# A change to a kernel

A Trainium2 kernel in Tile for eight cores. Each change is traced through the code before it is run; then its result is given, and at the end why.

## The inputs

From the reference program:

~~~python
kernel_name = 'mk_perceiver_d1_seqx_r2_4b3488'
~~~

The reference program's inputs, by name, type and shape, before any split over the cores:

~~~text
x: bfloat16 [32, 64, 512]
ctx_1024: bfloat16 [32, 1601, 512]
L0_xattn_w_sim: bfloat16 [1536]
L0_xattn_b_sim: bfloat16 [1]
L0_xattn_W_qv: bfloat16 [2048, 512]
L0_xattn_b_qv: bfloat16 [512]
L0_attn_Wq: bfloat16 [512, 512]
L0_attn_bq: bfloat16 [512]
L0_attn_Wk: bfloat16 [512, 512]
L0_attn_bk: bfloat16 [512]
L0_attn_Wv: bfloat16 [512, 512]
L0_attn_bv: bfloat16 [512]
L0_attn_Wm: bfloat16 [512, 512]
L0_attn_bm: bfloat16 [512]
L0_ffn_w_router: bfloat16 [8, 512]
L0_ffn_w1_stack: bfloat16 [8, 512, 512]
L0_ffn_w2_stack: bfloat16 [8, 512, 512]
L0_ffn_ws1: bfloat16 [1024, 512]
L0_ffn_ws2: bfloat16 [512, 1024]
~~~

## The kernel

This version passes the check below. Lines that stand in the diff are not repeated here, as marked.

~~~python
from contextlib import ExitStack
from concourse import mybir
import concourse.bass as bass
from concourse.masks import make_identity
BF = mybir.dt.bfloat16
F32 = mybir.dt.float32
A = mybir.AluOpType
AF = mybir.ActivationFunctionType
AX = mybir.AxisListType
G8 = [list(range(8))]
C8 = ("core_a", "core_b", "hbm")
def input_shard_spec():
    return {
        "x": (C8, None, None),
        "ctx_1024": (C8, None, None),
        "L0_ffn_w1_stack": (C8, None, None),
        "L0_ffn_w2_stack": (C8, None, None),
        "L0_ffn_ws1": (C8, None),
        "L0_ffn_ws2": (None, C8),
    }
class K:
    def b1(k, shape):
        return k.wk.tile(shape, BF, name="b1k", bufs=6)
    def b2(k, shape):
        return k.wk.tile(shape, BF, name="b2k", bufs=3)
def allgather(tc, every, mine):
    with tc.collective(replica_groups=G8, shared_outs=[every], sems=1) as cc:
        (recv,) = cc.sems
        inc = cc.remote_dma_broadcast_einops(every, mine, remote_sem=recv, repeat="R p f -> S p R f")
        cc.wait_inc(recv, inc, acquire=[every])
def ln_stats(nc, k, src):
    st = k.wk.tile([128, 6], F32, name="ln_st", bufs=2)
    mv = k.wk.tile([128, 2], F32, name="ln_mv", bufs=2)
    rs = k.wk.tile([128, 1], F32, name="ln_rs", bufs=2)
    nc.vector.bn_stats(out=st[:], in_=src)
    nc.vector.bn_aggr(out=mv[:], in_=st[:])
    nc.scalar.activation(rs[:], mv[:, 1:2], AF.Ln, bias=k.eps[:])
    nc.scalar.activation(rs[:], rs[:], AF.Exp, scale=-0.5)
    return mv, rs
def layernorm(nc, k, src, dst):
    mv, rs = ln_stats(nc, k, src)
    nc.vector.tensor_scalar(out=dst, in0=src, scalar1=mv[:, 0:1], scalar2=rs[:], op0=A.subtract, op1=A.mult)
    return mv, rs
def transpose4(nc, k, src, dst, eng):
    tp = k.ps.tile([128, 8, 128], BF, name="tp", bufs=2)
    for d in range(4):
        nc.tensor.transpose(tp[:, d, :], src[:, d * 128:(d + 1) * 128], k.idb[:])
    if eng == "v":
        nc.vector.tensor_copy(out=dst, in_=tp[:, 0:4, :])
    else:
        nc.scalar.copy(out=dst, in_=tp[:, 0:4, :])
def bank(k, i, dt=F32):
# ... lines 53 to 296 stand in the diff
    g = k.wk.tile([128, 8], F32, name="gg", bufs=2)
    gs = k.wk.tile([128, 1], F32, name="gs", bufs=2)
# ... lines 299 to 314 stand in the diff
                lhsT = k.rs[:, e * 4 + fb, cb * 128:cb * 128 + 128]
            else:
                lhsT = k.r1[:, e, cb * 512 + fb * 128:cb * 512 + fb * 128 + 128]
            nc.tensor.matmul(p[:, fb * 128:fb * 128 + 128], lhsT, s.hT[:, cb, :], start=(cb == 0), stop=(cb == 3))
    r = k.b1([128, 4, 128])
    nc.scalar.activation(r[:], p[:].rearrange("p (f t) -> p f t", f=4), AF.Relu)
    if kind == "s":
        u = k.ar.tile([128, 4, 128], BF, name="us%d%d" % (P, e), offset=O_US + (P * 2 + e) * 1024)
        nc.vector.tensor_tensor(out=u[:], in0=r[:], in1=r[:], op=A.mult)
    else:
        v = k.b1([128, 4, 128])
        nc.vector.tensor_tensor(out=v[:], in0=r[:], in1=s.G[:, e, :].unsqueeze(1).to_broadcast([128, 4, 128]), op=A.mult)
        u = k.ar.tile([128, 4, 128], BF, name="u%d%d" % (P, e), offset=O_U + (P * 8 + e) * 1024)
        nc.vector.tensor_tensor(out=u[:], in0=r[:], in1=v[:], op=A.mult)
    return u
def mm2_rhs(k, kind, e, fb, lo, hi):
    if kind == "s":
        return k.rs[:, e * 4 + fb, 512 + lo:512 + hi]
    return k.r2[:, e, fb * 512 + lo:fb * 512 + hi]
def emit_out(tc, nc, k, P, o, lo, hi):
    n = hi - lo
    s = k.st[P]
    ob = k.wk.tile([128, n], BF, name="o%d%d" % (P, lo))
    nc.vector.tensor_tensor(out=ob[:], in0=o, in1=s.x2[:, lo:hi], op=A.add)
    every = k.ar.tile([128, 8, n], BF, name="ev%d%d" % (P, lo), offset=O_WA + P * 8192 + lo * 16)
    allgather(tc, every[:], ob[:])
    for b in range(2):
        nc.sync.dma_start(out=k.out[:, :, :].rearrange("(r q b) i d -> q b i r d", q=2, b=2)[P, b][:, :, lo:hi], in_=every[64 * b:64 * b + 64])
O_C = (0, 13312, 26624, 39936)
O_CT = (53248, 66560, 79872, 53248)
O_OWN = 79872
O_WQV = 93184
O_WA = 109568
O_RS = 0
O_R2 = 16384
# ... lines 350 to 355 stand in the diff
    k.out = outs[0]
    with ExitStack() as es:
        wk = k.wk = es.enter_context(tc.tile_pool(name="wk", bufs=1))
        ar = k.ar = es.enter_context(tc.tile_pool(name="ar", bufs=1))
        k.ps = es.enter_context(tc.tile_pool(name="ps", bufs=1, space=bass.MemoryType.PSUM))
# ... lines 361 to 368 stand in the diff
        nc.vector.memset(k.eps[:], 1e-5)
        k.idf = wk.tile([128, 128], F32, name="idf")
        nc.gpsimd.tensor_copy(out=k.idf[:], in_=k.idb[:])
        k.onf = wk.tile([128, 128], F32, name="onf")
# ... lines 373 to 382 stand in the diff
            src = ins["ctx_1024"][b, 0:1536, :].rearrange("(p n) d -> p n d", p=128)
            if ha:
                nc.gpsimd.memset(c[64:128, 12, :], 0.0)
                nc.sync.dma_start(out=c[:, 6:12, :], in_=src[:, 6:12, :])
# ... lines 387 to 418 stand in the diff
        k.mask = wk.tile([128, 256], BF, name="mask")
        nc.gpsimd.memset(k.mask[:], 0.0)
# ... lines 421 to 478 stand in the diff
~~~

## The check

Each version is built for the chip and then run in the instruction-level simulator with its race detector on. The run must end, and the outputs must be finite and agree with the reference within bounds. A version can fail by a data race, a semaphore race, a deadlock, NaN or inf, wrong values, a read of memory that it has not written, or a refusal by the build. The simulator fills memory that was never written with NaN and refuses most reads of bytes that still belong to an earlier tile. Tile gives a tile its slot at its first write; tiles of one tag take their slots in the order in which the code first writes them, while other ready work may be reordered; a deadlock over slots is found when the kernel is built. The race detector takes semaphore waits and drains, with what follows from them, as order. Queue order serves between TensorE's matmuls and transposes, except in the row-tile case below; on another engine it does not order a compute instruction's write after an earlier compute instruction's read, whatever the distance. It also counts as data races, when nothing orders them, two engines on one PSUM bank and 32-partition quadrant, reads included; two matmuls from different row tiles of one tiling mode into one bank and quadrant; and two Pool instructions in which different Q7 cores both read or both write the same 16 partitions, the cores being counted from each operand's start partition. A wait on an engine's compute instruction covers its earlier compute instructions. Most reads of SBUF or PSUM bytes last written under another tensor's name are refused, padding included.

## Change 1, to the kernel above

~~~diff
--- before.py
+++ after.py
@@ -53,244 +53,276 @@
     return k.ps.tile([128, 512], F32, name="s%d" % i, bufs=1)
 def acc(k):
     return k.ps.tile([128, 512], F32, name="acc", bufs=2)
-def own_weights(nc, k, own, send):
-    jobs = []
-    for cb in range(4):
-        jobs.append((own[:, 4096 + cb * 128: 4096 + cb * 128 + 128], cb * 128))
-    for cb in range(4):
-        jobs.append((own[:, 4608 + cb * 128: 4608 + cb * 128 + 128], 512 + cb * 128))
-    for cb in range(4):
-        for fb in range(4):
-            jobs.append((own[:, fb * 512 + cb * 128: fb * 512 + cb * 128 + 128], 1024 + cb * 512 + fb * 128))
-    for fb in range(4):
-        for db in range(4):
-            jobs.append((own[:, 2048 + db * 512 + fb * 128: 2048 + db * 512 + fb * 128 + 128], 3072 + fb * 512 + db * 128))
-    for g in range(5):
-        tp = k.ps.tile([128, 8, 128], BF, name="tp", bufs=2)
-        for j in range(8):
-            nc.tensor.transpose(tp[:, j, :], jobs[g * 8 + j][0], k.idb[:])
-        d0 = jobs[g * 8][1]
-        nc.scalar.copy(out=send[:, d0:d0 + 1024].rearrange("p (a b) -> p a b", a=8), in_=tp[:])
-def stage1_pre(nc, k, P):
+OWN_JOBS = (
+    [(4096 + cb * 128, cb * 128) for cb in range(4)]
+    + [(4608 + cb * 128, 512 + cb * 128) for cb in range(4)]
+    + [(fb * 512 + cb * 128, 1024 + cb * 512 + fb * 128) for cb in range(4) for fb in range(4)]
+    + [(2048 + db * 512 + fb * 128, 3072 + fb * 512 + db * 128) for fb in range(4) for db in range(4)]
+)
+def own_group(nc, k, g):
+    tp = k.ps.tile([128, 8, 128], BF, name="tp", bufs=2)
+    for j in range(8):
+        o, _ = OWN_JOBS[g * 8 + j]
+        nc.tensor.transpose(tp[:, j, :], k.own[:, o:o + 128], k.idb[:])
+    d0 = OWN_JOBS[g * 8][1]
+    nc.scalar.copy(out=k.send[:, d0:d0 + 1024].rearrange("p (a b) -> p a b", a=8), in_=tp[:])
+def s1_ln(nc, k, P):
     s = k.st[P]
     s.h = k.wk.tile([128, 512], BF, name="h", bufs=2)
     s.mv, s.rs = layernorm(nc, k, k.x[:, P, :], s.h[:])
-    h3 = k.b1([128, 512])
-    nc.vector.tensor_tensor(out=h3[:], in0=s.h[:], in1=k.wsim[:, 1024:1536], op=A.mult)
-    nc.vector.tensor_tensor(out=h3[:], in0=h3[:], in1=k.wsim[:, 512:1024], op=A.add)
+def s1_xT(nc, k, P):
+    s = k.st[P]
+    s.xT = k.b1([128, 4, 128])
+    transpose4(nc, k, k.x[:, P, :], s.xT[:], "s")
+def s1_hT(nc, k, P):
+    s = k.st[P]
+    s.ft = k.wk.tile([128, 16, 128], BF, name="ft", bufs=2)
+    transpose4(nc, k, s.h, s.ft[:, 0:4, :], "s")
+def s1_h3(nc, k, P):
+    s = k.st[P]
+    s.h3 = k.b1([128, 512])
+    nc.vector.tensor_tensor(out=s.h3[:], in0=s.h[:], in1=k.wsim[:, 1024:1536], op=A.mult)
+    nc.vector.tensor_tensor(out=s.h3[:], in0=s.h3[:], in1=k.wsim[:, 512:1024], op=A.add)
+def s1_c1(nc, k, P):
+    s = k.st[P]
     s.c1 = k.wk.tile([128, 1], F32, name="c1", bufs=2)
     junk = k.b1([128, 512])
     nc.vector.scalar_tensor_tensor(out=junk[:], in0=s.h[:], scalar=1.0, in1=k.wsim[:, 0:512], op0=A.mult, op1=A.mult, accum_out=s.c1[:])
+def s1_w3(nc, k, P):
+    s = k.st[P]
     s.w3 = k.wk.tile([128, 16, 128], BF, name="w3", bufs=2)
     for q in range(2):
         tp = k.ps.tile([128, 8, 128], BF, name="tp", bufs=2)
         for j in range(8):
             kk = q * 8 + j
-            src = h3[:, (kk // 2) * 64:(kk // 2) * 64 + 64].rearrange("p (d two) -> p two d", two=2)[:, kk % 2, :]
+            src = s.h3[:, (kk // 2) * 64:(kk // 2) * 64 + 64].rearrange("p (d two) -> p two d", two=2)[:, kk % 2, :]
             for J in range(4):
                 nc.tensor.transpose(tp[32 * J:32 * J + 32, j, :], src, k.idb[:], tile_position=(0, 32 * J))
-        if q:
-            nc.vector.tensor_copy(out=s.w3[:, 8:16, :], in_=tp[:])
-        else:
-            nc.scalar.copy(out=s.w3[:, 0:8, :], in_=tp[:])
-    s.ft = k.wk.tile([128, 16, 128], BF, name="ft", bufs=2)
-    transpose4(nc, k, s.h, s.ft[:, 0:4, :], "v")
-def stage1_x(nc, k, P):
-    s = k.st[P]
-    xT = k.b1([128, 4, 128])
-    transpose4(nc, k, k.x[:, P, :], xT[:], "s")
-    if P == 0:
-        cs = acc(k)
-        for f in range(4):
-            nc.tensor.matmul(cs[:], k.onb[:], k.wqv[:, f, :], start=(f == 0), stop=(f == 3))
-        k.cs = k.wk.tile([128, 512], F32, name="cs")
-        nc.scalar.copy(out=k.cs[:], in_=cs[:])
+        nc.scalar.copy(out=s.w3[:, q * 8:q * 8 + 8, :], in_=tp[:])
+def s1_cs(nc, k):
+    cs = acc(k)
+    for f in range(4):
+        nc.tensor.matmul(cs[:], k.onb[:], k.wqv[:, f, :], start=(f == 0), stop=(f == 3))
+    k.cs = k.wk.tile([128, 512], F32, name="cs")
+    nc.scalar.copy(out=k.cs[:], in_=cs[:])
+def s1_zx(nc, k, P):
+    s = k.st[P]
     zx = acc(k)
     for f in range(4):
-        nc.tensor.matmul(zx[:], xT[:, f, :], k.wqv[:, f, :], start=(f == 0), stop=(f == 3))
+        nc.tensor.matmul(zx[:], s.xT[:, f, :], k.wqv[:, f, :], start=(f == 0), stop=(f == 3))
     s.xb = k.wk.tile([128, 512], F32, name="xb", bufs=2)
-    nc.vector.tensor_tensor(out=s.xb[:], in0=k.x[:, P, :], in1=k.bqv[:], op=A.add)
+    nc.gpsimd.tensor_tensor(out=s.xb[:], in0=k.x[:, P, :], in1=k.bqv[:], op=A.add)
     nm = k.wk.tile([128, 1], F32, name="nm", bufs=2)
     nc.vector.tensor_scalar(out=nm[:], in0=s.mv[:, 0:1], scalar1=s.rs[:], scalar2=-1.0, op0=A.mult, op1=A.mult)
     nc.vector.scalar_tensor_tensor(out=s.xb[:], in0=zx[:], scalar=s.rs[:], in1=s.xb[:], op0=A.mult, op1=A.add)
     nc.vector.scalar_tensor_tensor(out=s.xb[:], in0=k.cs[:], scalar=nm[:], in1=s.xb[:], op0=A.mult, op1=A.add)
 JN = (416, 416, 385, 384)
 NR = ((0, 6), (6, 13))
-def ctx_transpose(nc, k, b, ha):
+def s1_ct(nc, k, b, ha):
     lo, hi = NR[ha]
     nc.vector.transpose(out=k.ct[b][:, lo:hi, :].rearrange("p a b -> p (a b)").bitcast(F32), in_=k.c[b][:, lo:hi, :].rearrange("p a b -> p (a b)").bitcast(F32))
-def stage1(nc, k, P):
-    s = k.st[P]
-    cs = [k.c[2 * P], k.c[2 * P + 1]]
+def s1_S(nc, k, P, ha):
+    s = k.st[P]
     cts = [k.ct[2 * P], k.ct[2 * P + 1]]
-    S = [bank(k, J) for J in range(4)]
-    for ha in range(2):
-        lo = NR[ha][0]
-        for b in range(2):
-            ctx_transpose(nc, k, 2 * P + b, ha)
-        for kk in range(16):
-            for J in range(4):
-                hi = NR[ha][1] - (1 if ha and J == 3 else 0)
-                for b in range(2):
-                    mv = cts[b][32 * J:32 * J + 32, lo:hi, :].rearrange("p n (d j two) -> p n d j two", d=8, two=2)[:, :, kk // 2, :, kk % 2]
-                    nc.tensor.matmul(S[J][64 * b:64 * b + 64, lo * 32:hi * 32], s.w3[32 * J:32 * J + 32, kk, 64 * b:64 * b + 64], mv,
-                                     start=(kk == 0), stop=(kk == 15), tile_position=(32 * J, 64 * b))
+    if ha == 0:
+        s.S = [bank(k, J) for J in range(4)]
+    lo = NR[ha][0]
+    for kk in range(16):
+        for J in range(4):
+            hi = NR[ha][1] - (1 if ha and J == 3 else 0)
+            for b in range(2):
+                mv = cts[b][32 * J:32 * J + 32, lo:hi, :].rearrange("p n (d j two) -> p n d j two", d=8, two=2)[:, :, kk // 2, :, kk % 2]
+                nc.tensor.matmul(s.S[J][64 * b:64 * b + 64, lo * 32:hi * 32], s.w3[32 * J:32 * J + 32, kk, 64 * b:64 * b + 64], mv,
+                                 start=(kk == 0), stop=(kk == 15), tile_position=(32 * J, 64 * b))
+def s1_max(nc, k, P):
+    s = k.st[P]
     m4 = k.wk.tile([128, 4], F32, name="m4", bufs=2)
     for J in range(4):
-        nc.vector.tensor_reduce(out=m4[:, J:J + 1], in_=S[J][:, 0:JN[J]], axis=AX.X, op=A.max)
-    mx = k.wk.tile([128, 2], F32, name="mx", bufs=2)
-    nc.vector.tensor_reduce(out=mx[:, 0:1], in_=m4[:], axis=AX.X, op=A.max)
-    nc.vector.tensor_scalar(out=mx[:, 1:2], in0=mx[:, 0:1], scalar1=-1.0, scalar2=None, op0=A.mult)
-    Pm = k.wk.tile([128, 13, 4, 32], BF, name="Pm", bufs=1)
-    s4 = k.wk.tile([128, 4], F32, name="s4", bufs=2)
+        nc.vector.tensor_reduce(out=m4[:, J:J + 1], in_=s.S[J][:, 0:JN[J]], axis=AX.X, op=A.max)
+    s.mx = k.wk.tile([128, 2], F32, name="mx", bufs=2)
+    nc.vector.tensor_reduce(out=s.mx[:, 0:1], in_=m4[:], axis=AX.X, op=A.max)
+    nc.vector.tensor_scalar(out=s.mx[:, 1:2], in0=s.mx[:, 0:1], scalar1=-1.0, scalar2=None, op0=A.mult)
+def s1_exp(nc, k, P):
+    s = k.st[P]
+    s.Pm = k.wk.tile([128, 13, 4, 32], BF, name="Pm", bufs=1)
+    s.s5 = k.wk.tile([128, 5], F32, name="s5", bufs=2)
     for J in range(4):
-        n = JN[J] // 32
-        if J == 2:
-            nc.scalar.activation(Pm[:, 0:12, J, :], S[J][:, 0:384].rearrange("p (n j) -> p n j", j=32), AF.Exp, bias=mx[:, 1:2], accum_out=s4[:, J:J + 1])
-            e1 = k.wk.tile([128, 1], F32, name="e1", bufs=2)
-            nc.scalar.activation(e1[:], S[J][:, 384:385], AF.Exp, bias=mx[:, 1:2])
-            nc.vector.tensor_copy(out=Pm[:, 12, 2, 0:1], in_=e1[:])
-        else:
-            nc.scalar.activation(Pm[:, 0:n, J, :], S[J][:, 0:n * 32].rearrange("p (n j) -> p n j", j=32), AF.Exp, bias=mx[:, 1:2], accum_out=s4[:, J:J + 1])
+        n = (13, 13, 12, 12)[J]
+        nc.scalar.activation(s.Pm[:, 0:n, J, :], s.S[J][:, 0:n * 32].rearrange("p (n j) -> p n j", j=32), AF.Exp, bias=s.mx[:, 1:2], accum_out=s.s5[:, J:J + 1])
+    nc.scalar.activation(s.s5[:, 4:5], s.S[2][:, 384:385], AF.Exp, bias=s.mx[:, 1:2])
+def s1_pn(nc, k, P):
+    s = k.st[P]
+    nc.vector.tensor_copy(out=s.Pm[:, 12, 2, 0:1], in_=s.s5[:, 4:5])
     sm = k.wk.tile([128, 1], F32, name="sm", bufs=2)
-    nc.vector.tensor_reduce(out=sm[:], in_=s4[:], axis=AX.X, op=A.add)
-    nc.vector.tensor_tensor(out=sm[:], in0=sm[:], in1=e1[:], op=A.add)
+    nc.vector.tensor_reduce(out=sm[:], in_=s.s5[:], axis=AX.X, op=A.add)
     nc.vector.reciprocal(out=sm[:], in_=sm[:])
-    Pf = Pm[:].rearrange("p n j i -> p (n j i)")
-    nc.vector.tensor_scalar(out=Pf[:, 0:1601], in0=Pf[:, 0:1601], scalar1=sm[:], scalar2=None, op0=A.mult)
-    PT = k.wk.tile([128, 13, 128], BF, name="PT", bufs=1)
+    s.Pf = s.Pm[:].rearrange("p n j i -> p (n j i)")
+    nc.vector.tensor_scalar(out=s.Pf[:, 0:1601], in0=s.Pf[:, 0:1601], scalar1=sm[:], scalar2=None, op0=A.mult)
+def s1_PT(nc, k, P):
+    s = k.st[P]
+    s.PT = k.wk.tile([128, 13, 128], BF, name="PT", bufs=1)
     tp = k.ps.tile([128, 8, 128], BF, name="tp", bufs=2)
     for n in range(8):
-        nc.tensor.transpose(tp[:, n, :], Pf[:, n * 128:n * 128 + 128], k.idb[:])
-    nc.vector.tensor_copy(out=PT[:, 0:8, :], in_=tp[:])
+        nc.tensor.transpose(tp[:, n, :], s.Pf[:, n * 128:n * 128 + 128], k.idb[:])
+    nc.vector.tensor_copy(out=s.PT[:, 0:8, :], in_=tp[:])
     tp = k.ps.tile([128, 8, 128], BF, name="tp", bufs=2)
     for n in range(8, 12):
-        nc.tensor.transpose(tp[:, n - 8, :], Pf[:, n * 128:n * 128 + 128], k.idb[:])
-    nc.tensor.transpose(tp[0:65, 4, :], Pf[:, 1536:1601], k.idb[:])
-    nc.scalar.copy(out=PT[:, 8:12, :], in_=tp[:, 0:4, :])
-    nc.scalar.copy(out=PT[0:65, 12, :], in_=tp[0:65, 4, :])
+        nc.tensor.transpose(tp[:, n - 8, :], s.Pf[:, n * 128:n * 128 + 128], k.idb[:])
+    nc.tensor.transpose(tp[0:65, 4, :], s.Pf[:, 1536:1601], k.idb[:])
+    nc.scalar.copy(out=s.PT[:, 8:12, :], in_=tp[:, 0:4, :])
+    nc.scalar.copy(out=s.PT[0:65, 12, :], in_=tp[0:65, 4, :])
+def s1_hq(nc, k, P):
+    s = k.st[P]
+    cs = [k.c[2 * P], k.c[2 * P + 1]]
     hq = acc(k)
     for d in range(4):
         for b in range(2):
             for n in range(13):
                 kp = 128 if n < 12 else 65
-                nc.tensor.matmul(hq[:, d * 128 + b * 64:d * 128 + b * 64 + 64], cs[b][0:kp, n, d * 128:d * 128 + 128], PT[0:kp, n, b * 64:b * 64 + 64],
+                nc.tensor.matmul(hq[:, d * 128 + b * 64:d * 128 + b * 64 + 64], cs[b][0:kp, n, d * 128:d * 128 + 128], s.PT[0:kp, n, b * 64:b * 64 + 64],
                                  start=(n == 0), stop=(n == 12))
     nc.scalar.copy(out=s.ft[:, 4:8, :], in_=hq[:].rearrange("p (d t) -> p d t", d=4))
     nc.vector.tensor_tensor(out=s.ft[:, 8:12, :], in0=s.ft[:, 0:4, :], in1=s.ft[:, 4:8, :], op=A.mult)
-    L = k.wk.tile([128, 1], F32, name="L", bufs=2)
-    nc.vector.tensor_tensor(out=L[:], in0=mx[:, 0:1], in1=s.c1[:], op=A.add)
+def s1_b1(nc, k, P):
+    s = k.st[P]
+    s.L = k.wk.tile([128, 1], F32, name="L", bufs=2)
+    nc.vector.tensor_tensor(out=s.L[:], in0=s.mx[:, 0:1], in1=s.c1[:], op=A.add)
     dg = k.wk.tile([128, 128], F32, name="dg", bufs=2)
-    nc.vector.tensor_scalar(out=dg[:], in0=k.idf[:], scalar1=L[:], scalar2=None, op0=A.mult)
+    nc.vector.tensor_scalar(out=dg[:], in0=k.idf[:], scalar1=s.L[:], scalar2=None, op0=A.mult)
     lb = acc(k)
     nc.tensor.matmul(lb[:, 0:128], k.onf[:], dg[:], start=True, stop=True)
     bm = k.wk.tile([128, 2], F32, name="bmx", bufs=2)
-    nc.vector.tensor_reduce(out=bm[:], in_=lb[:, 0:128].rearrange("p (b i) -> p b i", b=2), axis=AX.X, op=A.max)
-    nc.vector.tensor_scalar(out=bm[:], in0=bm[:], scalar1=-1.0, scalar2=None, op0=A.mult)
-    Be = k.wk.tile([128, 2], BF, name="Be", bufs=2)
-    nc.vector.memset(Be[:], 0.0)
-    nc.scalar.activation(Be[0:64, 0:1], L[0:64, :], AF.Exp, bias=bm[0:64, 0:1])
-    nc.scalar.activation(Be[64:128, 1:2], L[64:128, :], AF.Exp, bias=bm[64:128, 1:2])
+    nc.vector.tensor_reduce(out=bm[:], in_=lb[:, 0:128].rearrange("p (b i) -> p b i", b=2), axis=AX.X, op=A.max, negate=True)
+    s.Be = k.wk.tile([128, 2], BF, name="Be", bufs=2)
+    nc.vector.memset(s.Be[:], 0.0)
+    nc.scalar.activation(s.Be[0:64, 0:1], s.L[0:64, :], AF.Exp, bias=bm[0:64, 0:1])
+    nc.scalar.activation(s.Be[64:128, 1:2], s.L[64:128, :], AF.Exp, bias=bm[64:128, 1:2])
+def s1_b2(nc, k, P):
+    s = k.st[P]
     hc = acc(k)
     for d in range(4):
-        nc.tensor.matmul(hc[:, d * 2:d * 2 + 2], s.h[:, d * 128:d * 128 + 128], Be[:], start=True, stop=True)
-    nc.tensor.matmul(hc[:, 8:10], k.onb[:], Be[:], start=True, stop=True)
+        nc.tensor.matmul(hc[:, d * 2:d * 2 + 2], s.h[:, d * 128:d * 128 + 128], s.Be[:], start=True, stop=True)
+    nc.tensor.matmul(hc[:, 8:10], k.onb[:], s.Be[:], start=True, stop=True)
     rb = k.wk.tile([128, 2], F32, name="rb", bufs=2)
     nc.vector.reciprocal(out=rb[:], in_=hc[:, 8:10])
     hcs = k.wk.tile([128, 4, 2], F32, name="hcs", bufs=2)
     nc.vector.tensor_tensor(out=hcs[:], in0=hc[:, 0:8].rearrange("p (d b) -> p d b", b=2), in1=rb[:].unsqueeze(1).to_broadcast([128, 4, 2]), op=A.mult)
     nc.vector.tensor_tensor(out=s.ft[:, 12:16, :].rearrange("p d (b i) -> p d b i", b=2), in0=s.ft[:, 0:4, :].rearrange("p d (b i) -> p d b i", b=2),
                             in1=hcs[:].unsqueeze(3).to_broadcast([128, 4, 2, 64]), op=A.mult)
+def s1_z(nc, k, P):
+    s = k.st[P]
     z = acc(k)
     for n, f in enumerate([12, 13, 14, 15, 4, 5, 6, 7, 8, 9, 10, 11]):
         nc.tensor.matmul(z[:], s.ft[:, f, :], k.wqv[:, f, :], start=(n == 0), stop=(n == 11))
     s.x1 = s.xb
     nc.vector.tensor_tensor(out=s.x1[:], in0=z[:], in1=s.xb[:], op=A.add)
-def stage2(nc, k, P):
-    s = k.st[P]
-    h = k.b1([128, 512])
-    layernorm(nc, k, s.x1[:], h[:])
+def s2_ln(nc, k, P):
+    s = k.st[P]
+    s.h2 = k.b1([128, 512])
+    layernorm(nc, k, s.x1[:], s.h2[:])
+def s2_hT(nc, k, P):
+    s = k.st[P]
+    s.h2T = k.b1([128, 4, 128])
+    transpose4(nc, k, s.h2, s.h2T[:], "s")
     s.x1b = s.x1
     nc.vector.tensor_tensor(out=s.x1b[:], in0=s.x1[:], in1=k.bm[:], op=A.add)
-    hT = k.b1([128, 4, 128])
-    transpose4(nc, k, h, hT[:], "s")
-    qkT = k.b2([128, 2, 4, 128])
+def s2_qk(nc, k, P):
+    s = k.st[P]
+    s.qkT = k.b2([128, 2, 4, 128])
     for w in range(2):
         q = acc(k)
         for ob in range(4):
             for cb in range(4):
-                nc.tensor.matmul(q[:, ob * 128:ob * 128 + 128], k.wa[:, w, cb, ob * 128:ob * 128 + 128], hT[:, cb, :], start=(cb == 0), stop=(cb == 3))
-        nc.vector.tensor_tensor(out=qkT[:, w], in0=q[:].rearrange("p (o t) -> p o t", o=4), in1=k.bT[:, w * 4:w * 4 + 4].unsqueeze(2).to_broadcast([128, 4, 128]), op=A.add)
+                nc.tensor.matmul(q[:, ob * 128:ob * 128 + 128], k.wa[:, w, cb, ob * 128:ob * 128 + 128], s.h2T[:, cb, :], start=(cb == 0), stop=(cb == 3))
+        nc.vector.tensor_tensor(out=s.qkT[:, w], in0=q[:].rearrange("p (o t) -> p o t", o=4), in1=k.bT[:, w * 4:w * 4 + 4].unsqueeze(2).to_broadcast([128, 4, 128]), op=A.add)
+def s2_v(nc, k, P):
+    s = k.st[P]
     v = acc(k)
     for b in range(2):
         for cb in range(4):
             for h2 in range(2):
-                nc.tensor.matmul(v[64 * h2:64 * h2 + 64, b * 256:b * 256 + 256], hT[:, cb, b * 64:b * 64 + 64],
+                nc.tensor.matmul(v[64 * h2:64 * h2 + 64, b * 256:b * 256 + 256], s.h2T[:, cb, b * 64:b * 64 + 64],
                                  k.wa[:, 2, cb, :].rearrange("p (hp two d) -> p hp two d", two=2, d=32)[:, :, h2, :],
                                  start=(cb == 0), stop=(cb == 3), tile_position=(0, 64 * h2))
-    V = k.wk.tile([128, 2, 8, 33], BF, name="V", bufs=2)
-    nc.vector.memset(V[:, :, :, 32:33], 1.0)
-    nc.vector.tensor_tensor(out=V[:, :, :, 0:32], in0=v[:].rearrange("p (b h d) -> p b h d", b=2, h=8), in1=k.bvp[:].unsqueeze(1).to_broadcast([128, 2, 8, 32]), op=A.add)
-    S = [bank(k, g) for g in range(4)]
+    s.V = k.wk.tile([128, 2, 8, 33], BF, name="V", bufs=2)
+    nc.vector.memset(s.V[:, :, :, 32:33], 1.0)
+    nc.vector.tensor_tensor(out=s.V[:, :, :, 0:32], in0=v[:].rearrange("p (b h d) -> p b h d", b=2, h=8), in1=k.bvp[:].unsqueeze(1).to_broadcast([128, 2, 8, 32]), op=A.add)
+def s2_sc(nc, k, P):
+    s = k.st[P]
+    S = s.S2 = [bank(k, g) for g in range(4)]
     for g in range(4):
         nc.tensor.matmul(S[g][:, 0:256], k.idb[:], k.mask[:], start=True, stop=False)
     for ob in range(4):
         for g in range(4):
             for b in range(2):
-                nc.tensor.matmul(S[g][64 * b:64 * b + 64, ob * 64:ob * 64 + 64], qkT[32 * g:32 * g + 32, 0, ob, b * 64:b * 64 + 64],
-                                 qkT[32 * g:32 * g + 32, 1, ob, b * 64:b * 64 + 64], start=False, stop=(ob == 3), tile_position=(32 * g, 64 * b))
+                nc.tensor.matmul(S[g][64 * b:64 * b + 64, ob * 64:ob * 64 + 64], s.qkT[32 * g:32 * g + 32, 0, ob, b * 64:b * 64 + 64],
+                                 s.qkT[32 * g:32 * g + 32, 1, ob, b * 64:b * 64 + 64], start=False, stop=(ob == 3), tile_position=(32 * g, 64 * b))
+def s2_sm(nc, k, P):
+    s = k.st[P]
     m = k.wk.tile([128, 4, 4], F32, name="am", bufs=2)
-    Pb = k.b2([128, 4, 4, 64])
+    s.Pb = k.b2([128, 4, 4, 64])
     for g in range(4):
-        sg = S[g][:, 0:256].rearrange("p (o t) -> p o t", o=4)
+        sg = s.S2[g][:, 0:256].rearrange("p (o t) -> p o t", o=4)
         nc.vector.tensor_reduce(out=m[:, g, :], in_=sg, axis=AX.X, op=A.max)
         sc = k.wk.tile([128, 4, 64], F32, name="sc", bufs=2)
         nc.vector.tensor_tensor(out=sc[:], in0=sg, in1=m[:, g, :].unsqueeze(2).to_broadcast([128, 4, 64]), op=A.subtract)
-        nc.scalar.activation(Pb[:, :, g, :], sc[:], AF.Exp, scale=32.0 ** -0.5)
+        nc.scalar.activation(s.Pb[:, :, g, :], sc[:], AF.Exp, scale=32.0 ** -0.5)
+def s2_PT(nc, k, P):
+    s = k.st[P]
     tp = k.ps.tile([128, 8, 128], BF, name="tp", bufs=2)
-    Pf = Pb[:].rearrange("p o g t -> p (o g t)")
+    Pf = s.Pb[:].rearrange("p o g t -> p (o g t)")
     for hp in range(8):
         nc.tensor.transpose(tp[:, hp, :], Pf[:, hp * 128:hp * 128 + 128], k.idb[:])
-    PT = k.b2([128, 8, 128])
-    nc.scalar.copy(out=PT[:], in_=tp[:])
+    s.aPT = k.b2([128, 8, 128])
+    nc.vector.tensor_copy(out=s.aPT[:], in_=tp[:])
+def s2_pv(nc, k, P):
+    s = k.st[P]
     av = [bank(k, h2) for h2 in range(2)]
     for hp in range(8):
         for b in range(2):
             for h2 in range(2):
-                nc.tensor.matmul(av[h2][64 * b:64 * b + 64, hp * 33:hp * 33 + 33], PT[64 * h2:64 * h2 + 64, hp, b * 64:b * 64 + 64], V[64 * h2:64 * h2 + 64, b, hp, :],
+                nc.tensor.matmul(av[h2][64 * b:64 * b + 64, hp * 33:hp * 33 + 33], s.aPT[64 * h2:64 * h2 + 64, hp, b * 64:b * 64 + 64], s.V[64 * h2:64 * h2 + 64, b, hp, :],
                                  start=True, stop=True, tile_position=(64 * h2, 64 * b))
-    at = k.b1([128, 8, 2, 32])
+    s.at = k.b1([128, 8, 2, 32])
     ri = k.wk.tile([128, 2, 8, 1], F32, name="ri", bufs=2)
     for h2 in range(2):
         a3 = av[h2][:, 0:264].rearrange("p (h d) -> p h d", d=33)
         nc.vector.reciprocal(out=ri[:, h2], in_=a3[:, :, 32:33])
-        nc.vector.tensor_tensor(out=at[:, :, h2, :], in0=a3[:, :, 0:32], in1=ri[:, h2].to_broadcast([128, 8, 32]), op=A.mult)
-    atT = k.b1([128, 4, 128])
-    transpose4(nc, k, at[:].rearrange("p a b c -> p (a b c)"), atT[:], "s")
+        nc.vector.tensor_tensor(out=s.at[:, :, h2, :], in0=a3[:, :, 0:32], in1=ri[:, h2].to_broadcast([128, 8, 32]), op=A.mult)
+def s2_at(nc, k, P):
+    s = k.st[P]
+    s.atT = k.b1([128, 4, 128])
+    transpose4(nc, k, s.at[:].rearrange("p a b c -> p (a b c)"), s.atT[:], "s")
+def s2_o(nc, k, P):
+    s = k.st[P]
     z = acc(k)
     for cb in range(4):
-        nc.tensor.matmul(z[:], atT[:, cb, :], k.wa[:, 3, cb, :], start=(cb == 0), stop=(cb == 3))
+        nc.tensor.matmul(z[:], s.atT[:, cb, :], k.wa[:, 3, cb, :], start=(cb == 0), stop=(cb == 3))
     s.x2 = s.x1b
     nc.vector.tensor_tensor(out=s.x2[:], in0=z[:], in1=s.x1b[:], op=A.add)
-def stage3_pre(nc, k, P):
-    s = k.st[P]
-    h = k.wk.tile([128, 512], F32, name="hf", bufs=1)
-    layernorm(nc, k, s.x2[:], h[:])
+def s3_ln(nc, k, P):
+    s = k.st[P]
+    s.hf = k.wk.tile([128, 512], F32, name="hf", bufs=1)
+    layernorm(nc, k, s.x2[:], s.hf[:])
+def s3_T(nc, k, P):
+    s = k.st[P]
     tp = acc(k)
     for cb in range(4):
-        nc.tensor.transpose(tp[:, cb * 128:cb * 128 + 128], h[:, cb * 128:cb * 128 + 128], k.idf[:])
+        nc.tensor.transpose(tp[:, cb * 128:cb * 128 + 128], s.hf[:, cb * 128:cb * 128 + 128], k.idf[:])
     s.hT = k.wk.tile([128, 4, 128], BF, name="h3T", bufs=2)
     nc.scalar.copy(out=s.hT[:], in_=tp[:].rearrange("p (c t) -> p c t", c=4))
-    hTf = k.wk.tile([128, 4, 128], F32, name="hTf", bufs=1)
-    nc.vector.tensor_copy(out=hTf[:], in_=tp[:].rearrange("p (c t) -> p c t", c=4))
+    s.hTf = k.wk.tile([128, 4, 128], F32, name="hTf", bufs=1)
+    nc.vector.tensor_copy(out=s.hTf[:], in_=tp[:].rearrange("p (c t) -> p c t", c=4))
+def s3_r(nc, k, P):
+    s = k.st[P]
     lg = acc(k)
     for cb in range(4):
-        nc.tensor.matmul(lg[:, 0:8], hTf[:, cb, :], k.wrT[:, cb, :], start=(cb == 0), stop=(cb == 3))
+        nc.tensor.matmul(lg[:, 0:8], s.hTf[:, cb, :], k.wrT[:, cb, :], start=(cb == 0), stop=(cb == 3))
     l = k.wk.tile([128, 8], F32, name="lgs", bufs=2)
     nc.vector.tensor_copy(out=l[:], in_=lg[:, 0:8])
     m8 = k.wk.tile([128, 8], F32, name="m8", bufs=2)
     nc.vector.max(out=m8[:], in_=l[:])
-    nm = k.wk.tile([128, 1], F32, name="nm", bufs=2)
+    nm = k.wk.tile([128, 1], F32, name="gnm", bufs=2)
     nc.vector.tensor_scalar(out=nm[:], in0=m8[:, 0:1], scalar1=-1.0, scalar2=None, op0=A.mult)
     e = k.wk.tile([128, 8], F32, name="ge", bufs=2)
     nc.scalar.activation(e[:], l[:], AF.Exp, bias=nm[:])
@@ -299,16 +331,18 @@
     nc.vector.scalar_tensor_tensor(out=g[:], in0=l[:], scalar=m8[:, 1:2], in1=e[:], op0=A.is_ge, op1=A.mult, accum_out=gs[:])
     nc.vector.reciprocal(out=gs[:], in_=gs[:])
     nc.vector.tensor_scalar(out=g[:], in0=g[:], scalar1=gs[:], scalar2=None, op0=A.mult)
-    D = k.b2([128, 8, 128])
-    nc.vector.tensor_tensor(out=D[:], in0=k.idb[:].unsqueeze(1).to_broadcast([128, 8, 128]), in1=g[:].unsqueeze(2).to_broadcast([128, 8, 128]), op=A.mult)
+    s.D = k.b2([128, 8, 128])
+    nc.vector.tensor_tensor(out=s.D[:], in0=k.idb[:].unsqueeze(1).to_broadcast([128, 8, 128]), in1=g[:].unsqueeze(2).to_broadcast([128, 8, 128]), op=A.mult)
+def s3_g(nc, k, P):
+    s = k.st[P]
     s.G = k.wk.tile([128, 8, 128], BF, name="G", bufs=2)
     for q in range(2):
         gb = bank(k, 2 + q)
-        nc.tensor.matmul(gb[:], k.onb[:], D[:, 4 * q:4 * q + 4, :].rearrange("p e t -> p (e t)"), start=True, stop=True)
+        nc.tensor.matmul(gb[:], k.onb[:], s.D[:, 4 * q:4 * q + 4, :].rearrange("p e t -> p (e t)"), start=True, stop=True)
         nc.scalar.copy(out=s.G[:, 4 * q:4 * q + 4, :], in_=gb[:].rearrange("p (e t) -> p e t", e=4))
 def mm1(nc, k, P, kind, e, b):
     s = k.st[P]
-    p = bank(k, b)
+    p = acc(k) if b < 0 else bank(k, b)
     for fb in range(4):
         for cb in range(4):
             if kind == "s":
@@ -350,6 +384,128 @@
 O_R1 = 53248
 O_U = O_WQV
 O_US = 49152
+def mm2(nc, k, dst, items, n0, lo, hi):
+    n = n0
+    for kind, e, u in items:
+        for fb in range(4):
+            nc.tensor.matmul(dst, u[:, fb, :], mm2_rhs(k, kind, e, fb, lo, hi), start=(n == 0), stop=(n == 39))
+            n += 1
+def small_T(nc, k, small, small2):
+    k.bT = k.wk.tile([128, 8], BF, name="bT")
+    tp = k.ps.tile([128, 8, 128], BF, name="tp", bufs=2)
+    nc.tensor.transpose(tp[:, 4, 0:8], small2[:], k.idb[0:8, 0:8])
+    for cb in range(4):
+        nc.tensor.transpose(tp[:, cb, 0:8], small[0:8, cb * 128:cb * 128 + 128], k.idb[0:8, 0:8])
+    nc.vector.tensor_copy(out=k.bT[:], in_=tp[:, 4, 0:8])
+    k.wrT = k.wk.tile([128, 4, 8], F32, name="wrT")
+    nc.vector.tensor_copy(out=k.wrT[:], in_=tp[:, 0:4, 0:8])
+def schedule(tc, nc, k, small, small2):
+    def do(f, *a):
+        f(nc, k, *a)
+    do(s1_ln, 0)
+    do(s1_ln, 1)
+    do(s1_xT, 0)
+    do(s1_hT, 0)
+    do(s1_xT, 1)
+    do(s1_hT, 1)
+    do(s1_ct, 0, 0)
+    do(s1_h3, 0)
+    do(s1_w3, 0)
+    do(s1_h3, 1)
+    do(s1_w3, 1)
+    do(s1_ct, 1, 0)
+    do(s1_c1, 0)
+    do(s1_c1, 1)
+    do(s1_ct, 0, 1)
+    do(s1_S, 0, 0)
+    do(s1_ct, 1, 1)
+    do(s1_S, 0, 1)
+    do(s1_ct, 2, 0)
+    do(s1_max, 0)
+    do(s1_exp, 0)
+    do(s1_ct, 3, 0)
+    do(s1_pn, 0)
+    do(s1_S, 1, 0)
+    do(s1_PT, 0)
+    do(s1_ct, 2, 1)
+    do(s1_ct, 3, 1)
+    do(s1_b1, 0)
+    do(s1_hq, 0)
+    do(s1_b2, 0)
+    do(s1_S, 1, 1)
+    do(s1_cs)
+    do(s1_zx, 0)
+    do(s1_zx, 1)
+    do(s1_max, 1)
+    do(s1_exp, 1)
+    do(s1_z, 0)
+    do(s1_pn, 1)
+    do(s1_PT, 1)
+    do(s2_ln, 0)
+    do(s1_b1, 1)
+    do(s1_hq, 1)
+    do(s1_b2, 1)
+    do(s2_hT, 0)
+    do(small_T, small, small2)
+    do(s2_qk, 0)
+    do(s1_z, 1)
+    do(s2_v, 0)
+    do(s2_sc, 0)
+    do(s2_ln, 1)
+    do(own_group, 0)
+    k.rs = k.ar.tile([128, 8, 1024], BF, name="rs", offset=O_RS)
+    allgather(tc, k.rs[:], k.send[:, 0:1024])
+    do(s2_hT, 1)
+    do(s2_sm, 0)
+    do(s2_qk, 1)
+    do(s2_v, 1)
+    for g in range(1, 5):
+        do(own_group, g)
+    k.r1 = k.ar.tile([128, 8, 2048], BF, name="r1", offset=O_R1)
+    k.r2 = k.ar.tile([128, 8, 2048], BF, name="r2", offset=O_R2)
+    with tc.collective(replica_groups=G8, shared_outs=[k.r1[:], k.r2[:]], sems=2) as cc:
+        sa, sb = cc.sems
+        i1 = cc.remote_dma_broadcast_einops(k.r1[:], k.send[:, 1024:3072], remote_sem=sa, repeat="R p f -> S p R f")
+        i2 = cc.remote_dma_broadcast_einops(k.r2[:], k.send[:, 3072:5120], remote_sem=sb, repeat="R p f -> S p R f")
+        cc.wait_inc(sa, i1, acquire=[k.r1[:]])
+        cc.wait_inc(sb, i2, acquire=[k.r2[:]])
+    do(s2_PT, 0)
+    do(s2_pv, 0)
+    do(s2_sc, 1)
+    do(s2_at, 0)
+    do(s2_o, 0)
+    do(s2_sm, 1)
+    do(s3_ln, 0)
+    do(s2_PT, 1)
+    do(s3_T, 0)
+    do(s2_pv, 1)
+    us = [[], []]
+    do(s2_at, 1)
+    us[0].append(("s", 0, mm1(nc, k, 0, "s", 0, -1)))
+    do(s2_o, 1)
+    us[0].append(("s", 1, mm1(nc, k, 0, "s", 1, 3)))
+    do(s3_ln, 1)
+    do(s3_r, 0)
+    do(s3_T, 1)
+    do(s3_g, 0)
+    us[1].append(("s", 0, mm1(nc, k, 1, "s", 0, 0)))
+    do(s3_r, 1)
+    us[1].append(("s", 1, mm1(nc, k, 1, "s", 1, 1)))
+    do(s3_g, 1)
+    o = acc(k)
+    mm2(nc, k, o[:], us[0], 0, 0, 512)
+    oh = [acc(k), bank(k, 3)]
+    for q in range(2):
+        mm2(nc, k, oh[q][:, 0:256], us[1], 0, q * 256, q * 256 + 256)
+    for e in range(8):
+        us[0].append(("e", e, mm1(nc, k, 0, "e", e, e % 3)))
+    mm2(nc, k, o[:], us[0][2:], 8, 0, 512)
+    emit_out(tc, nc, k, 0, o[:], 0, 512)
+    for e in range(8):
+        us[1].append(("e", e, mm1(nc, k, 1, "e", e, e % 3)))
+    for q in range(2):
+        mm2(nc, k, oh[q][:, 0:256], us[1][2:], 8, q * 256, q * 256 + 256)
+        emit_out(tc, nc, k, 1, oh[q][:, 0:256], q * 256, q * 256 + 256)
 def kernel(tc, ins, outs):
     nc = tc.nc
     k = K()
@@ -361,8 +517,6 @@
         nc.scalar.preload_act_table_set("natural_log_exp_and_others")
         k.x = wk.tile([128, 2, 512], BF, name="x")
         nc.sync.dma_start(out=k.x[:], in_=ins["x"][:, :, :].rearrange("(P b) i d -> (b i) P d", P=2))
-        k.wsim = wk.tile([128, 1536], BF, name="wsim")
-        nc.scalar.dma_start(out=k.wsim[:], in_=ins["L0_xattn_w_sim"][:].partition_broadcast(128))
         k.idb = wk.tile([128, 128], BF, name="idb")
         make_identity(nc, k.idb[:])
         k.eps = wk.tile([128, 1], F32, name="eps")
@@ -373,10 +527,10 @@
         nc.gpsimd.memset(k.onf[:], 1.0)
         k.onb = wk.tile([128, 128], BF, name="onb")
         nc.gpsimd.memset(k.onb[:], 1.0)
-        send = wk.tile([128, 5120], BF, name="send")
+        send = k.send = wk.tile([128, 5120], BF, name="send")
         k.st = [K(), K()]
         k.c = [ar.tile([128, 13, 512], BF, name="c%d" % b, offset=O_C[b]) for b in range(4)]
-        k.ct = [ar.tile([128, 13, 512], BF, name="ct%d" % b, offset=O_CT[b]) for b in range(3)]
+        k.ct = [ar.tile([128, 13, 512], BF, name="ct%d" % b, offset=O_CT[b]) for b in range(4)]
         def load_ctx(b, ha):
             c = k.c[b]
             lo, hi = NR[ha]
@@ -387,32 +541,42 @@
                 nc.sync.dma_start(out=c[0:65, 12, :], in_=ins["ctx_1024"][b, 1536:1601, :])
             else:
                 nc.sync.dma_start(out=c[:, 0:6, :], in_=src[:, 0:6, :])
+        load_ctx(0, 0)
+        k.wsim = wk.tile([128, 1536], BF, name="wsim")
+        nc.sync.dma_start(out=k.wsim[:], in_=ins["L0_xattn_w_sim"][:].partition_broadcast(128))
+        load_ctx(1, 0)
+        load_ctx(0, 1)
+        load_ctx(1, 1)
         for ha in range(2):
-            for b in range(2):
+            for b in range(2, 4):
                 load_ctx(b, ha)
-        own = ar.tile([128, 5120], BF, name="own", offset=O_OWN)
+        k.wqv = ar.tile([128, 16, 512], BF, name="wqv", offset=O_WQV)
+        wq_src = ins["L0_xattn_W_qv"][:, :].rearrange("(f p) d -> p f d", p=128)
+        nc.sync.dma_start(out=k.wqv[:, 0:4], in_=wq_src[:, 0:4])
+        k.bqv = wk.tile([128, 512], BF, name="bqv")
+        nc.sync.dma_start(out=k.bqv[:], in_=ins["L0_xattn_b_qv"][:].partition_broadcast(128))
+        nc.sync.dma_start(out=k.wqv[:, 4:16], in_=wq_src[:, 4:16])
+        small = wk.tile([8, 512], BF, name="small")
+        small2 = wk.tile([8, 128], BF, name="small2")
+        nc.sync.dma_start(out=small[0:8, :], in_=ins["L0_ffn_w_router"][:, :])
+        nc.sync.dma_start(out=small2[0:4, :], in_=ins["L0_attn_bq"][:].rearrange("(o p) -> o p", o=4))
+        nc.sync.dma_start(out=small2[4:8, :], in_=ins["L0_attn_bk"][:].rearrange("(o p) -> o p", o=4))
+        k.wa = ar.tile([128, 4, 4, 512], BF, name="wa", offset=O_WA)
+        def load_wa(w):
+            nm = ["L0_attn_Wq", "L0_attn_Wk", "L0_attn_Wv", "L0_attn_Wm"][w]
+            nc.sync.dma_start(out=k.wa[:, w], in_=ins[nm][:, :].rearrange("(c p) o -> p c o", p=128))
+        for w in range(3):
+            load_wa(w)
+        bvb = wk.tile([128, 8, 2, 32], BF, name="bvb")
+        nc.sync.dma_start(out=bvb[:].rearrange("p a b c -> p (a b c)"), in_=ins["L0_attn_bv"][:].partition_broadcast(128))
+        k.bm = wk.tile([128, 512], BF, name="bm")
+        nc.sync.dma_start(out=k.bm[:], in_=ins["L0_attn_bm"][:].partition_broadcast(128))
+        own = k.own = ar.tile([128, 5120], BF, name="own", offset=O_OWN)
         nc.sync.dma_start(out=own[:, 4096:4608], in_=ins["L0_ffn_ws1"][:, :])
         nc.sync.dma_start(out=own[:, 4608:5120].rearrange("p (a c) -> p a c", a=4), in_=ins["L0_ffn_ws2"][:, :].rearrange("(a p) c -> p a c", p=128))
         nc.sync.dma_start(out=own[:, 0:2048].rearrange("p (a c) -> p a c", a=4), in_=ins["L0_ffn_w1_stack"][0, :, :].rearrange("(a p) c -> p a c", p=128))
         nc.sync.dma_start(out=own[:, 2048:4096].rearrange("p (a c) -> p a c", a=4), in_=ins["L0_ffn_w2_stack"][0, :, :].rearrange("(a p) c -> p a c", p=128))
-        k.wqv = ar.tile([128, 16, 512], BF, name="wqv", offset=O_WQV)
-        wq_src = ins["L0_xattn_W_qv"][:, :].rearrange("(f p) d -> p f d", p=128)
-        nc.sync.dma_start(out=k.wqv[:, 0:4], in_=wq_src[:, 0:4])
-        nc.sync.dma_start(out=k.wqv[:, 4:16], in_=wq_src[:, 4:16])
-        k.bqv = wk.tile([128, 512], BF, name="bqv")
-        nc.scalar.dma_start(out=k.bqv[:], in_=ins["L0_xattn_b_qv"][:].partition_broadcast(128))
-        for b in range(2, 4):
-            for ha in range(2):
-                load_ctx(b, ha)
-        small = wk.tile([8, 512], BF, name="small")
-        nc.scalar.dma_start(out=small[0:8, :], in_=ins["L0_ffn_w_router"][:, :])
-        small2 = wk.tile([8, 128], BF, name="small2")
-        nc.scalar.dma_start(out=small2[0:4, :], in_=ins["L0_attn_bq"][:].rearrange("(o p) -> o p", o=4))
-        nc.scalar.dma_start(out=small2[4:8, :], in_=ins["L0_attn_bk"][:].rearrange("(o p) -> o p", o=4))
-        bvb = wk.tile([128, 8, 2, 32], BF, name="bvb")
-        nc.scalar.dma_start(out=bvb[:].rearrange("p a b c -> p (a b c)"), in_=ins["L0_attn_bv"][:].partition_broadcast(128))
-        k.bm = wk.tile([128, 512], BF, name="bm")
-        nc.scalar.dma_start(out=k.bm[:], in_=ins["L0_attn_bm"][:].partition_broadcast(128))
+        load_wa(3)
         k.bvp = wk.tile([128, 8, 32], BF, name="bvp")
         nc.gpsimd.tensor_copy(out=k.bvp[0:64], in_=bvb[0:64, :, 0, :])
         nc.gpsimd.tensor_copy(out=k.bvp[64:128], in_=bvb[64:128, :, 1, :])
@@ -421,58 +585,6 @@
         for b in range(2):
             m = k.mask[64 * b:64 * b + 64, :].rearrange("p (o t) -> p o t", o=4)
             nc.gpsimd.affine_select(out=m, in_=m, compare_op=A.is_ge, fill=-1e12, base=0, pattern=[[0, 4], [-1, 64]], channel_multiplier=1)
-        k.wa = ar.tile([128, 4, 4, 512], BF, name="wa", offset=O_WA)
-        for w, nm in enumerate(["L0_attn_Wq", "L0_attn_Wk", "L0_attn_Wv", "L0_attn_Wm"]):
-            nc.sync.dma_start(out=k.wa[:, w], in_=ins[nm][:, :].rearrange("(c p) o -> p c o", p=128))
-        stage1_pre(nc, k, 0)
-        stage1_pre(nc, k, 1)
-        own_weights(nc, k, own, send)
-        stage1_x(nc, k, 0)
-        stage1_x(nc, k, 1)
-        stage1(nc, k, 0)
-        k.rs = ar.tile([128, 8, 1024], BF, name="rs", offset=O_RS)
-        allgather(tc, k.rs[:], send[:, 0:1024])
-        k.ct.append(ar.tile([128, 13, 512], BF, name="ct3", offset=O_CT[3]))
-        stage1(nc, k, 1)
-        k.r1 = ar.tile([128, 8, 2048], BF, name="r1", offset=O_R1)
-        k.r2 = ar.tile([128, 8, 2048], BF, name="r2", offset=O_R2)
-        with tc.collective(replica_groups=G8, shared_outs=[k.r1[:], k.r2[:]], sems=2) as cc:
-            sa, sb = cc.sems
-            i1 = cc.remote_dma_broadcast_einops(k.r1[:], send[:, 1024:3072], remote_sem=sa, repeat="R p f -> S p R f")
-            i2 = cc.remote_dma_broadcast_einops(k.r2[:], send[:, 3072:5120], remote_sem=sb, repeat="R p f -> S p R f")
-            cc.wait_inc(sa, i1, acquire=[k.r1[:]])
-            cc.wait_inc(sb, i2, acquire=[k.r2[:]])
-        k.bT = wk.tile([128, 8], BF, name="bT")
-        tp = k.ps.tile([128, 8, 128], BF, name="tp", bufs=2)
-        nc.tensor.transpose(tp[:, 4, 0:8], small2[:], k.idb[0:8, 0:8])
-        for cb in range(4):
-            nc.tensor.transpose(tp[:, cb, 0:8], small[0:8, cb * 128:cb * 128 + 128], k.idb[0:8, 0:8])
-        nc.vector.tensor_copy(out=k.bT[:], in_=tp[:, 4, 0:8])
-        k.wrT = wk.tile([128, 4, 8], F32, name="wrT")
-        nc.vector.tensor_copy(out=k.wrT[:], in_=tp[:, 0:4, 0:8])
-        for P in range(2):
-            stage2(nc, k, P)
-        for P in range(2):
-            stage3_pre(nc, k, P)
-        us = [[], []]
-        o = [acc(k)]
-        def mm2(dst, P, n0, items, lo, hi):
-            n = n0
-            for kind, e, u in items:
-                for fb in range(4):
-                    nc.tensor.matmul(dst, u[:, fb, :], mm2_rhs(k, kind, e, fb, lo, hi), start=(n == 0), stop=(n == 39))
-                    n += 1
-        for P in range(2):
-            for e in range(2):
-                us[P].append(("s", e, mm1(nc, k, P, "s", e, e + 2 * P)))
-        mm2(o[0][:], 0, 0, us[0], 0, 512)
-        for e in range(8):
-            us[0].append(("e", e, mm1(nc, k, 0, "e", e, e % 4)))
-        mm2(o[0][:], 0, 8, us[0][2:], 0, 512)
-        emit_out(tc, nc, k, 0, o[0][:], 0, 512)
-        for e in range(8):
-            us[1].append(("e", e, mm1(nc, k, 1, "e", e, e % 4)))
-        oh = [bank(k, 0), bank(k, 1)]
-        for q in range(2):
-            mm2(oh[q][:, 0:256], 1, 0, us[1], q * 256, q * 256 + 256)
-            emit_out(tc, nc, k, 1, oh[q][:, 0:256], q * 256, q * 256 + 256)
+        ET = mybir.EngineType
+        with tc.manual_schedule(engines={ET.PE, ET.DVE, ET.Activation}):
+            schedule(tc, nc, k, small, small2)
~~~

### Trace

1. The diff, in order.
- `own_weights` becomes `OWN_JOBS` and `own_group`, with the same offsets, reading `k.own` and writing `k.send`; it uses tag `tp`.
- `stage1_pre`, `stage1_x` and `stage1` split into `s1_*`; tags b1k, tp, acc, s0–s3, Pm, PT. `s4` becomes a 5-wide `s5`. The `xb` add moves to Pool. `bmx` uses `negate=True`.
- `stage2` and `stage3_pre` split into `s2_*` and `s3_*`; tags b1k, b2k, acc. The router's `nm` is renamed `gnm`.
- `mm1` takes `acc` when b < 0. `mm2` becomes a module function, `small_T` is a function, and `schedule` fixes an order.
- In `kernel`, loads are reordered, all go on sync, `ct3` is created at once, `own` loads later, and PE, DVE and Activation run under `tc.manual_schedule`.

2. PSUM tags. tp has 2 slots, acc 2 and s0–s3 one each: 8 banks of 2 KiB, which is full. Does any function keep an acc tile while two more are wanted? `lb`, `hq`, `hc`, `cs`, `zx`, `z`, `q`, `v`, `tp` in `s3_T` and `lg` are all read out within their own function. Only `o = acc(k)` and `oh[0]` are held, and no acc follows them. Closed.

3. Banks s0–s3. `s.S` of pair 0 is last read in `s1_exp, 0`, which precedes `s1_S, 1, 0`. Pair 1's is last read in `s1_exp, 1`, before `s2_sc, 0`. `s2_pv, 0` takes s0 and s1 after `s2_sm, 0`, and `s2_sc, 1` takes all four after it. At the end `oh[1]` holds bank 3 while `e % 3` uses banks 0 to 2, as in trips e=0 → 0, e=4 → 1, e=7 → 1. No cycle.

4. b1k, 6 slots, in write order: xT0, xT1, h3_0, h3_1, junk0, junk1, then h2_0 as the seventh. Is xT0 done by then? `s1_zx, 0` and `s1_zx, 1` come before `s2_ln, 0`, and the h3 reads end in `s1_w3`. The later ones (h2T_0, h2_1, h2T_1, at_0, atT_0) replace tiles already read. At the thirteenth, at_1, h2_0 was read in `s2_hT, 0`. Closed.

5. b2k, 3 slots: qkT0, Pb0, qkT1, aPT0, Pb1, aPT1, D0, D1. aPT0 wants qkT0's slot, whose reader `s2_sc, 0` is earlier. Pb1 wants Pb0's, read in `s2_PT, 0`. aPT1 wants qkT1's, read in `s2_sc, 1`. D0 and D1 follow `s2_pv, 0` and `s2_PT, 1`. Every reader precedes.

6. Single-slot tags: `Pm` of pair 0 is last read in `s1_PT, 0`, and `PT` in `s1_hq, 0`, both before pair 1 writes. `hf` is read in `s3_T, 0` before `s3_ln, 1`, and `hTf` in `s3_r, 0` before `s3_T, 1`. The two-slot ln_mv and ln_rs tiles of stage 1 are last read in `s1_zx, 1`, before `s2_ln, 0` makes a third.

7. Operands. The Pool add reads `k.x` and `k.bqv` and writes `s.xb`, all in SBUF, so the Trainium skill's ban on PSUM for GpSimd does not apply. `s5` column 4 is written by the extra Exp before the 5-wide reduce, and columns 0 to 3 by `accum_out`. `Pm[:, 12, 2, 0:1]` is written before the 1601-wide scale. Nothing is read unwritten.

8. The arena, in bytes. c0–c3 fill 0–53248. ct0 is 53248–66560, ct1 66560–79872, ct2 79872–93184, and ct3 53248–66560. `own` is 79872 plus 10240, so 79872–90112. wqv is 93184–109568, wa 109568–125952.
- ct3 over ct0: `s1_ct, 3, 0` follows `s1_S, 0, 1`, ct0's last reader. Fine.
- rs (0–16384) over c0 and c1: after `s1_hq, 0`. r2 (16384–49152) over c1–c3: after `s1_hq, 1`. Fine.
- `u` over wqv and `ev` over wa come after the last `s1_z` and `s2_o`. Fine.
- `own` over ct2 remains.

9. Which of `own` and ct2 takes 79872–90112 first? In the old code the own loads came first, `own_weights` read them, and `stage1(nc, k, 1)` wrote ct2 only later: one direction. In the new code the first write of `own` is still textually first: `nc.sync.dma_start(out=own[:, 4096:4608], ...)` stands before `schedule(tc, nc, k, small, small2)`, while ct2 is first written by `do(s1_ct, 2, 0)` inside it. That ct2's `tile()` call stands earlier gives it nothing, since the place is taken at the first write.

10. Could the own load nevertheless go after ct2? It sits on the sync queue, reads only inputs, and its region is empty at the start, so nothing in the printed lines holds it back. ct2's write on DVE comes behind two layernorms, four ct transposes and pair 0's score work. A load that waited for ct2 would need ct2 to be the older owner, which the code order does not make it.

11. Following that order: ct2's first write, the DVE transpose in `s1_ct, 2, 0`, must wait until `own` is released. The release needs all readers: `own_group` 0 (after `s2_ln, 1`) and groups 1 to 4 (after `s2_v, 1`), transposes on TensorE. The fixed PE order puts `s1_S, 1, 0`, which reads `cts[0]` = ct2, before any `own_group`. It also puts there the stage 2 matmuls of pair 0 in `s2_qk`, `s2_v` and `s2_sc`, which need DVE work such as `s1_pn, 0` that stands after `s1_ct, 2, 0`.

12. The cycle: DVE `s1_ct, 2, 0` waits for the `own` transposes; PE reaches them only after `s1_S, 1, 0`; that waits for `s1_ct, 2, 0`. PE and DVE are both listed in `manual_schedule`, so neither can pull its part forward.

13. Remaining places: both collectives read `k.send` after the own groups that fill their ranges, 0–1024 after group 0 and 1024–5120 after group 4. r1 over `own` comes after all five groups. These add no fault.

14. Weighing: the pool tags all close in program order. The arena overlap of `own` and ct2 was resolved by running `own_weights` early, and the new order moves the readers behind ct2 while leaving the writes before it. Forecast: a deadlock over space, found at the build. The remaining doubt is whether the builder lets ct2 own the bytes before the sync loads.

Verdict before the run: it deadlocks (chance of passing: 17 in 100).

### Result

The version deadlocked.

~~~text
concourse.bass_interp.DeadlockException: Deadlock detected!
Tile rs_1445 (needed by I-1447, InstRemoteDMABroadcastHostgenTriggerAnt from kernel.py::27) is waiting for a slot of tag 'offset=0 bytes=16384 bufs=1 align_bytes=32' of pool 'ar' (bufs=1); live tiles on the bytes of that tag's free slots: c0_120, c1_121.
Tile ct2_126 (needed by I-643, InstStreamTranspose from kernel.py::123) is waiting for a slot of tag 'offset=79872 bytes=13312 bufs=1 align_bytes=32' of pool 'ar' (bufs=1); live tiles on the bytes of that tag's free slots: own_164.
If tiles on the same bytes must be live at the same time, give one of them other bytes, for example with offset= or a larger ring window.
Core 0, ins I-645, InstTensorReduce from kernel.py::141 deadlocked waiting for instruction I-643, InstStreamTranspose from kernel.py::123 to start in instruction I-645
Core 0, ins I-646, InstTensorReduce from kernel.py::141 deadlocked waiting for instruction I-645, InstTensorReduce from kernel.py::141 to start in instruction I-646
Core 0, ins I-647, InstTensorReduce from kernel.py::141 deadlocked waiting for instruction I-646, InstTensorReduce from kernel.py::141 to start in instruction I-647
Core 0, ins I-650, InstTensorReduce from kernel.py::143 deadlocked waiting for instruction I-648, InstTensorReduce from kernel.py::141 to complete in instruction I-650
Core 0, ins I-650, InstTensorReduce from kernel.py::143 deadlocked waiting for instruction I-645, InstTensorReduce from kernel.py::141 to complete in instruction I-650
Core 0, ins I-651, InstTensorScalarPtr from kernel.py::144 deadlocked waiting for instruction I-650, InstTensorReduce from kernel.py::143 to complete in instruction I-651
Core 0, ins I-654, InstActivation from kernels/tile_own_a59dd59434f
~~~

## Trying a fix

Steps 9 to 12 found it: `ct2_126`, needed by I-643, waits on bytes 79872 for `own_164`. I-645 onward and `rs_1445` behind `c0_120` and `c1_121` follow from that. The own loads need a place after ct2's last reader, `s1_S, 1, 1`; spare arena room is unproven.

~~~diff
--- before.py
+++ after.py
@@ -434,4 +434,5 @@
     do(s1_b2, 0)
     do(s1_S, 1, 1)
+    k.load_own()
     do(s1_cs)
     do(s1_zx, 0)
@@ -573,8 +574,10 @@
         nc.sync.dma_start(out=k.bm[:], in_=ins["L0_attn_bm"][:].partition_broadcast(128))
         own = k.own = ar.tile([128, 5120], BF, name="own", offset=O_OWN)
-        nc.sync.dma_start(out=own[:, 4096:4608], in_=ins["L0_ffn_ws1"][:, :])
-        nc.sync.dma_start(out=own[:, 4608:5120].rearrange("p (a c) -> p a c", a=4), in_=ins["L0_ffn_ws2"][:, :].rearrange("(a p) c -> p a c", p=128))
-        nc.sync.dma_start(out=own[:, 0:2048].rearrange("p (a c) -> p a c", a=4), in_=ins["L0_ffn_w1_stack"][0, :, :].rearrange("(a p) c -> p a c", p=128))
-        nc.sync.dma_start(out=own[:, 2048:4096].rearrange("p (a c) -> p a c", a=4), in_=ins["L0_ffn_w2_stack"][0, :, :].rearrange("(a p) c -> p a c", p=128))
+        def load_own():
+            nc.sync.dma_start(out=own[:, 4096:4608], in_=ins["L0_ffn_ws1"][:, :])
+            nc.sync.dma_start(out=own[:, 4608:5120].rearrange("p (a c) -> p a c", a=4), in_=ins["L0_ffn_ws2"][:, :].rearrange("(a p) c -> p a c", p=128))
+            nc.sync.dma_start(out=own[:, 0:2048].rearrange("p (a c) -> p a c", a=4), in_=ins["L0_ffn_w1_stack"][0, :, :].rearrange("(a p) c -> p a c", p=128))
+            nc.sync.dma_start(out=own[:, 2048:4096].rearrange("p (a c) -> p a c", a=4), in_=ins["L0_ffn_w2_stack"][0, :, :].rearrange("(a p) c -> p a c", p=128))
+        k.load_own = load_own
         load_wa(3)
         k.bvp = wk.tile([128, 8, 32], BF, name="bvp")
~~~

The four loads now come after every ct2 access and before `own_group` 0, so ct2 takes its bytes first and `own` waits only for matmuls that precede its readers. r1 still comes after `own`, no bytes are added, and `load_wa(3)` no longer stands behind these loads. The remaining risk is a fault that the deadlock hid, for example in the untried `negate=True` reduction or in the new Pool addition. The pool tags otherwise close in order. Chance of passing: 82 in 100.

The patched version passed the check.

The run confirms that the moved loads end the deadlock and that no second fault lay behind it; `negate=True` and the Pool addition pass too. The patch was not run on a chip. "The own loads need a place after ct2's last reader" is too strong: a first write after `do(s1_ct, 2, 0)` should already make `own` the later owner, which no run tested. The patch gives up only the early start of the `own` loads.

## Why change 1 failed

The rule is given with the check: a tile takes its place at its first write. Of tiles placed by offset that overlap, Tile keeps the first writes in program order, and each waits for the last use of the tiles written earlier on its bytes.

Before the change the same early loads and offsets were safe, because `own_weights(...)` read `own` before `stage1(nc, k, 1)` wrote ct2.

On a chip. The build stops while the instructions are being ordered, so no program exists and nothing reaches a chip.

The trace in hindsight. The forecast was right. Steps 9, 11 and 12 decided it: `own` first by first write, its readers behind ct2's readers on PE, and DVE waiting at `s1_ct, 2, 0`. Step 10 is loose in one point: ct2's write follows pair 0's score matmuls in the code, but those run on TensorE and `s1_max, 0` stands after the write, so no printed line makes DVE wait for them. The finding does not rest on that point. Step 12's claim that `manual_schedule` stops either engine pulling work forward rests on the printed name and engine list. The DVE lines of the message agree with it; the part printed shows no PE link. The doubt kept in step 14, whether ct2 might own the bytes before the sync loads, is settled by the message's list of live tiles. Step 8 passes over the `us` tiles on c3's bytes, 49152–53248, without harm to the finding. The trace named no second fault, and the patched version showed none: it passed with the closed pool tags of steps 2 to 6 left as they were.

To carry over. When a rewrite fixes the engine order and moves the readers of a tile that shares arena bytes with another, check that no reader of the tile written first stands behind the other tile's first write, or behind anything that depends on that write, whether through its own engine's fixed order or through what the reader needs. A reader that merely stands later in the code, with no such chain, is harmless.
